# A change to a kernel

A Trainium2 kernel in raw Bass. Each change is traced through the code before it is run; then its result is given, and at the end why.

## The inputs

From the reference program:

~~~python
kernel_name = 'mk_early_fusion_d1_tok_img1024_r4_df84ee'
~~~

The reference program's inputs, by name, type and shape:

~~~text
x: float32 [8, 3, 96, 96]
txt: float32 [8, 512, 256]
L0_tok_W: float32 [256, 768]
L0_tok_b: float32 [256]
L0_tok_cls_token: float32 [1, 1, 256]
L0_tok_pos_embed: float32 [1, 37, 256]
L0_attn_Wq: float32 [256, 256]
L0_attn_bq: float32 [256]
L0_attn_Wk: float32 [256, 256]
L0_attn_bk: float32 [256]
L0_attn_Wv: float32 [256, 256]
L0_attn_bv: float32 [256]
L0_attn_temperature: float32 [16, 1, 1]
L0_ffn_w_gate: float32 [704, 256]
L0_ffn_w_up: float32 [704, 256]
L0_ffn_w_down: float32 [256, 704]
~~~

## The kernel

This version passes the check below. Parts that the changes do not touch are left out, as marked.

~~~python
from collections import namedtuple
from contextlib import ExitStack
import concourse.bass as bass
from concourse import mybir
ALU = mybir.AluOpType
ACT = mybir.ActivationFunctionType
F32 = mybir.dt.float32
BF16 = mybir.dt.bfloat16
U32 = mybir.dt.uint32
AX_X = mybir.AxisListType.X
P = 128
EPS = 1e-5
GRID = 1.5 * 2.0**22
SHRINK = 1.0 + 2.0**-21
BLOCK = 16
EXPONENT = 0x7F800000
Tile = namedtuple("Tile", "i t turn rows parity first_row images")
Quad = namedtuple("Quad", "g u slot turn")
def ready(eng, sem, count):
    if isinstance(count, int) and count <= 0:
        return
    eng.wait_ge(sem, count)
def apart(eng, always):
    eng.wait_ge(always, 1)
def fusion_kernel(nc, x, txt, tok_w, tok_b, tok_cls, tok_pos, wq, bq, wk, bk, wv, bv, temperature,
                  w_gate, w_up, w_down, out):
    B, C, IMG, _ = x.shape
    _, T_TXT, D = txt.shape
    N_TOK = tok_pos.shape[1]
    PATCH = 16
    NPH = IMG // PATCH
    T = N_TOK + T_TXT
    H = temperature.shape[0]
    DH = D // H
    FF = w_gate.shape[0]
    KC_IN = C * PATCH * PATCH // P
    DC = D // P
    FC = (FF + P - 1) // P
    F_LAST = FF - (FC - 1) * P
    IMAGES = 3
    TOK_TILES = (B + IMAGES - 1) // IMAGES
    TXT_PER = T_TXT // P
    TILES = TOK_TILES + B * TXT_PER
    UNROLL = 4
    assert T_TXT % P == 0 and TXT_PER == UNROLL and PATCH * PATCH * C == KC_IN * P
    QH = 4
    QUADS = H // QH
    NQ = B * QUADS
    QR = QH * DH
    CH = T // P
    TAIL = T - CH * P
    TPAD = CH * P + 64
    QPAD = (CH + 1) * P
    TERMS_K = [0, 0, 0, 1, 1, 2]
    TERMS_V = [0, 1, 2, 0, 1, 0]
    NTERM = len(TERMS_K)
    NT = CH * QH + QH // 2
    SLOTS = 3
    PIECES = CH + 1
    assert QUADS == UNROLL and TAIL <= 64 and NT % SLOTS == 0 and NTERM * DH <= P
    qkv_s = nc.dram_tensor("qkv_scratch", [3, B * T, D], F32, kind="Internal").ap()
    split_s = nc.dram_tensor("split_scratch", [2, 3, B * D, T], BF16, kind="Internal").ap()
    attn_s = nc.dram_tensor("attn_scratch", [B * D, T], F32, kind="Internal").ap()
# ... lines 64 to 67 left out
    def tile_at(b, k):
        base = b * UNROLL
        i = TOK_TILES + base + k
        if isinstance(b, int) and i < TOK_TILES:
            images = min(IMAGES, B - IMAGES * i)
            return Tile(i, None, None, images * N_TOK, i % 2, None, range(IMAGES * i, IMAGES * i + images))
        row = (b + k // UNROLL) * T + N_TOK + P * (k % UNROLL)
        return Tile(i, base + k, b * (UNROLL // 2) + k // 2 + 1, P, (TOK_TILES + k) % 2, row, None)
    def tok_images(parity):
        return sum(min(IMAGES, B - IMAGES * i) for i in range(parity, TOK_TILES, 2))
    def run_steps(eng, stages):
        lags = [lag for lag, _ in stages]
        lo, hi = min(lags), max(lags)
        b0 = max(1, -(-max(0, -lo) // UNROLL))
        b1 = (TILES - TOK_TILES - UNROLL - hi) // UNROLL + 1
        b1 = min(b1, B)
        def step(b, k, static):
            for lag, stage in stages:
                if not static or 0 <= TOK_TILES + UNROLL * b + k + lag < TILES:
                    stage(tile_at(b, k + lag))
        for s in range(-hi, TOK_TILES + UNROLL * b0):
            step(0, s - TOK_TILES, True)
        with eng.Fori(b0, b1) as b:
            for k in range(UNROLL):
                step(b, k, False)
        for s in range(TOK_TILES + UNROLL * b1, TILES - lo):
            step(0, s - TOK_TILES, True)
    def run_quads(eng, body):
        def batch(b):
            for u in range(QUADS):
                body(lambda n, u=u: quad_at(b, u + n))
        batch(0)
        with eng.Fori(1, B - 1) as b:
            batch(b)
        batch(B - 1)
    def quad_at(b, k):
        return Quad(b * QUADS + k, k % QUADS, k % 2, b * (QUADS // 2) + k // 2 + 1)
    def number(q):
        return q.g if isinstance(q.g, int) else NQ // 2
    WQ, XQ, HQ, QS = 10, 11, 8, QH + 2
    CONSTS = 5
    REGION = 21600
    with ExitStack() as ctx:
        def sb(name, shape, dt=F32):
            return ctx.enter_context(nc.sbuf_tensor(name, shape, dt))
        def sem(name):
            return ctx.enter_context(nc.semaphore(name))
        ps = ctx.enter_context(nc.psum_tensor("ps", [P, 8 * 512], F32))
        def bank(n, rows, a, b, base=0):
            return ps[base:base + rows, 512 * n + a:512 * n + b]
# ... lines 118 to 136 left out
        qs = sb("q_scaled", [P, 2, PIECES, QH, 32])
# ... lines 138 to 142 left out
        def part(*shape, rows=P):
            n = 1
            for s in shape:
                n *= s
            ap = region[0:rows, at[0]:at[0] + n]
            at[0] += n
            assert at[0] <= REGION
            names = "abcde"[:len(shape)]
            if len(shape) > 1:
                ap = ap.rearrange(f"p ({' '.join(names)}) -> p {' '.join(names)}",
                                  **{names[k]: shape[k] for k in range(1, len(shape))})
            return ap
        GP = 88
        GA = FF // GP
# ... lines 157 to 204 left out
        c_out = part(2, D)
        x_in, tokw_in, maps_in, gate_in, up_in, down_in, wqkv_in, bqkv_in, temp_in = (
            sem(n) for n in ("x_in", "tokw_in", "maps_in", "gate_in", "up_in", "down_in", "wqkv_in", "bqkv_in",
                             "temp_in"))
        txt_in = sem("txt_in")
        const_set, ident_set, grid_set = sem("const_set"), sem("ident_set"), sem("grid_set")
        x_ordered = sem("x_ordered")
        x_turned, x_moved, tokw_turned, tokw_moved = (
            sem(n) for n in ("x_turned", "x_moved", "tokw_turned", "tokw_moved"))
        tok_mm, tok_add = sem("tok_mm"), sem("tok_add")
        wq_steps, w_turned, w_moved = sem("wq_steps"), sem("w_turned"), sem("w_moved")
        a_stat, a_rstd, a_norm, a_turned, a_moved, a_mm, a_add = (
            sem(n) for n in ("a_stat", "a_rstd", "a_norm", "a_turned", "a_moved", "a_mm", "a_add"))
        a_stored = [sem(f"a_stored{k}") for k in range(2)]
        a_stored_tok = [sem(f"a_stored_tok{k}") for k in range(2)]
        heads_in = [sem(f"heads_in{k}") for k in range(2)]
        split_steps = sem("split_steps")
        split_out = [sem(f"split_out{k}") for k in range(2)]
        stack_in = [sem(f"stack_in{k}") for k in range(2)]
        s_done, max_done, exp_done, rz_done, qs_done, av_done, o_moved, q_turned, q_moved = (
            sem(n) for n in ("s_done", "max_done", "exp_done", "rz_done", "qs_done", "av_done", "o_moved",
                             "q_turned", "q_moved"))
        o_stored = [sem(f"o_stored{k}") for k in range(2)]
        attn_in = [sem(f"attn_in{k}") for k in range(2)]
        attn_in_tok = sem("attn_in_tok")
        h2_done, c_stat, c_rstd, xq_steps, xq_turned, xq_moved, gu_done, silu_done = (
            sem(n) for n in ("h2_done", "c_stat", "c_rstd", "xq_steps", "xq_turned", "xq_moved", "gu_done",
                             "silu_done"))
        hq_steps, h_scaled, h_grid, h_quant, hq_turned, hq_moved, down_done, final_done = (
            sem(n) for n in ("hq_steps", "h_scaled", "h_grid", "h_quant", "hq_turned", "hq_moved", "down_done",
                             "final_done"))
        out_stored = [sem(f"out_stored{k}") for k in range(2)]
        out_stored_tok = [sem(f"out_stored_tok{k}") for k in range(2)]
        def rows_of(tile, a=0, b=D):
            if isinstance(tile.i, int):
                return hall[0:tile.rows, tile.i * D + a:tile.i * D + b]
            return hall[0:tile.rows, bass.ds(tile.i * D + a, b - a)]
        def image_rows(flat, n):
            return flat[n * T:n * T + N_TOK, :]
        def blocks(ap):
            return ap.rearrange("p (n e) -> p n e", e=BLOCK)
        def spread(ap, rows, n):
            return ap.rearrange("p (n e) -> p n e", e=1).to_broadcast([rows, n, BLOCK])
        def weight_turns(gate, up, down):
            for w in (gate, up):
                for kc in range(DC):
                    for a0 in range(0, GA, 4):
                        yield w[:, kc, a0 * GP:(a0 + 4) * GP], P, 4 * GP
            for kc in range(FC):
                rows = P if kc < FC - 1 else F_LAST
                yield down[0:rows, kc, :], rows, D
        block = ctx.enter_context(nc.Block())
        @block.sync
        def _(sp):
# ... lines 259 to 262 left out
            for k in range(IMAGES):
                r = k * N_TOK
                sp.dma_start(pmap[r:r + N_TOK, :], tok_pos[0, :, :]).then_inc(maps_in, 16)
                sp.dma_start(bmap[r:r + 1, :], tok_cls[0, :, :]).then_inc(maps_in, 16)
                sp.dma_start(bmap[r + 1:r + N_TOK, :], tok_b.partition_broadcast(N_TOK - 1)).then_inc(maps_in, 16)
            sp.dma_start(gate_q, w_gate.rearrange("(a p) k -> p a k", p=GP)).then_inc(gate_in, 16)
            sp.dma_start(up_q, w_up.rearrange("(a p) k -> p a k", p=GP)).then_inc(up_in, 16)
# ... lines 270 to 272 left out
            for n, b in enumerate((bq, bk, bv)):
                sp.dma_start(bqkv[:, n * D:(n + 1) * D], b.partition_broadcast(P)).then_inc(bqkv_in, 16)
            t_cols = temperature.rearrange("(u j) a b -> j (u a b)", j=QH)
            for j in range(QH):
                sp.dma_start(tempc[j * DH:(j + 1) * DH, :], t_cols[j, :].partition_broadcast(DH),
                             allow_slow_non_contiguous=True).then_inc(temp_in, 16)
            for n in range(B):
                c0 = (TOK_TILES + UNROLL * n) * D
                sp.dma_start(hall[:, c0:c0 + UNROLL * D].rearrange("p (j d) -> p j d", j=UNROLL),
                             txt[n, :, :].rearrange("(j p) d -> p j d", p=P)).then_inc(txt_in, 16)
            def store_qkv(tile):
                sp.wait_ge(a_add, tile.i + 1)
                if tile.t is None:
                    for k, n in enumerate(tile.images):
                        sp.dma_start(qkv_s[:, n * T:n * T + N_TOK, :].rearrange("a r c -> r a c"),
                                     qkv_out[k * N_TOK:(k + 1) * N_TOK, tile.parity, :, :]).then_inc(a_stored_tok[tile.parity], 16)
                else:
                    sp.dma_start(qkv_s[:, bass.ds(tile.first_row, P), :].rearrange("a r c -> r a c"),
                                 qkv_out[:, tile.parity, :, :]).then_inc(a_stored[tile.parity], 16)
            run_steps(sp, [(0, store_qkv)])
            def load_heads(q):
                ready(sp, split_steps, 9 * (q.g - 1))
                ready(sp, q_turned, q.g - 1)
                sp.dma_start(qkvh[:, q.slot, :, 0:T], qkv_heads[:, bass.ds(q.g * QR, QR), :].rearrange("a r t -> r a t"))\
                    .then_inc(heads_in[q.slot], 16)
            def store_split(q):
                sp.wait_ge(split_steps, 9 * (q.g + 1))
                sp.dma_start(split_s[:, :, bass.ds(q.g * QR, QR), :].rearrange("a m r t -> r (a m) t"),
                             parts[:, q.slot, :, :, :].rearrange("r a m t -> r (a m) t")).then_inc(split_out[q.slot], 16)
            def load_stacks(q):
                sp.wait_ge(split_out[q.slot], 16 * q.turn)
                ready(sp, s_done, NT * (q.g - 1))
                for n, (a, v) in enumerate(zip(TERMS_K, TERMS_V)):
                    for which, stack, m in ((0, kstack, a), (1, vstack, v)):
                        sp.dma_start(stack[n * DH:(n + 1) * DH, q.slot, :, 0:T],
                                     split_s[which, m, bass.ds(q.g * QR, QR), :].rearrange("(j d) t -> d j t", j=QH))\
                            .then_inc(stack_in[q.slot], 16)
            def store_attn(q):
                sp.wait_ge(o_moved, q.g + 1)
                for j in range(QH):
                    sp.dma_start(attn_s[bass.ds(q.g * QR + j * DH, DH), :], ot[32 * j:32 * j + DH, q.slot, :])\
                        .then_inc(o_stored[q.slot], 16)
            for k in range(2):
                sp.wait_ge(a_stored[k], 16 * (TILES - TOK_TILES) // 2)
                sp.wait_ge(a_stored_tok[k], 16 * tok_images(k))
            sp.wait_ge(const_set, CONSTS)
            load_heads(quad_at(0, 0))
            load_heads(quad_at(0, 1))
            store_split(quad_at(0, 0))
            load_stacks(quad_at(0, 0))
            load_heads(quad_at(0, 2))
            def quad(at):
                q = at(0)
                if number(q) < NQ - 1:
                    store_split(at(1))
                    load_stacks(at(1))
                if number(q) > 0:
                    store_attn(at(-1))
                if number(q) + 3 < NQ:
                    load_heads(at(3))
# ... lines 333 to 339 left out
            def load_attn(tile):
                if tile.t is None:
                    return
                if not isinstance(tile.t, int) or tile.t >= 2:
                    sp.wait_ge(h2_done, tile.i - 1)
                sp.dma_start(at_txt[:, tile.parity, :], attn_rows[bass.ds(tile.first_row, P), :])\
                    .then_inc(attn_in[tile.parity], 16)
            def store_out(tile):
                sp.wait_ge(final_done, tile.i + 1)
                if tile.t is None:
                    for k, n in enumerate(tile.images):
                        sp.dma_start(image_rows(out_rows, n), c_out[k * N_TOK:(k + 1) * N_TOK, tile.parity, :])\
                            .then_inc(out_stored_tok[tile.parity], 16)
                else:
                    sp.dma_start(out_rows[bass.ds(tile.first_row, P), :], c_out[:, tile.parity, :])\
                        .then_inc(out_stored[tile.parity], 16)
# ... lines 356 to 360 left out
        def _(pool):
            pool.memset(ident[:, :], 0.0).then_inc(ident_set, 1)
            pool.wait_ge(ident_set, 1)
            pool.affine_select(out=ident[:, :], in_=ident[:, :], compare_op=ALU.not_equal, fill=1.0,
                               base=0, pattern=[[-1, P]], channel_multiplier=1).then_inc(ident_set, 1)
            pool.memset(half[:, :], -0.5).then_inc(const_set, 1)
            pool.memset(xt_tok[:, :, :, 0:1], 0.0).then_inc(const_set, 1)
            pool.memset(kstack[:, :, :, T:TPAD], 0.0).then_inc(const_set, 1)
            pool.memset(qkvh[:, :, 0, T:QPAD], 0.0).then_inc(const_set, 1)
            pool.memset(qs[:, :, :, :, :], 0.0).then_inc(const_set, 1)
            pool.wait_ge(const_set, CONSTS)
            def project_rstd(tile):
                pool.wait_ge(a_stat, 3 * (tile.i + 1))
                pool.tensor_tensor(rstd[0:tile.rows, tile.parity, :], veps[0:tile.rows, tile.parity, :],
                                   half[0:tile.rows, :], ALU.pow).then_inc(a_rstd, 1)
            run_steps(pool, [(2, project_rstd)])
            def split_op(q, n):
                s = q.slot
                k, v = qkvh[:, s, 1, 0:T], qkvh[:, s, 2, 0:T]
                kp, vp = parts[:, s, 0, :, :], parts[:, s, 1, :, :]
                base = 9 * q.g
                if n == 1:
                    pool.wait_ge(heads_in[s], 16 * q.turn)
                    ready(pool, split_out[s], 16 * (q.turn - 1))
                    ready(pool, split_steps, base)
                    apart(pool, ident_set)
                    pool.tensor_scalar(kts, k, tempc[:, q.u:q.u + 1], 1.0, ALU.mult, ALU.mult)\
                        .then_inc(split_steps, 1)
                elif n == 2:
                    pool.tensor_scalar(kp[:, 0, :], k, tempc[:, q.u:q.u + 1], 1.0, ALU.mult, ALU.mult)\
                        .then_inc(split_steps, 1)
                elif n == 3:
                    pool.wait_ge(split_steps, base + 2)
                    pool.tensor_tensor(rest, kts, kp[:, 0, :], ALU.subtract).then_inc(split_steps, 1)
                elif n == 4:
                    pool.wait_ge(split_steps, base + 3)
                    apart(pool, ident_set)
                    pool.tensor_scalar(kp[:, 1, :], rest, 1.0, 0.0, ALU.mult, ALU.add).then_inc(split_steps, 1)
                elif n == 5:
                    pool.wait_ge(split_steps, base + 4)
                    pool.tensor_tensor(kp[:, 2, :], rest, kp[:, 1, :], ALU.subtract).then_inc(split_steps, 1)
                elif n == 6:
                    pool.tensor_scalar(vp[:, 0, :], v, 1.0, 0.0, ALU.mult, ALU.add).then_inc(split_steps, 1)
                elif n == 7:
                    pool.wait_ge(split_steps, base + 6)
                    pool.tensor_tensor(rest, v, vp[:, 0, :], ALU.subtract).then_inc(split_steps, 1)
                elif n == 8:
                    pool.wait_ge(split_steps, base + 7)
                    apart(pool, ident_set)
                    pool.tensor_scalar(vp[:, 1, :], rest, 1.0, 0.0, ALU.mult, ALU.add).then_inc(split_steps, 1)
                elif n == 9:
                    pool.wait_ge(split_steps, base + 8)
                    pool.tensor_tensor(vp[:, 2, :], rest, vp[:, 1, :], ALU.subtract).then_inc(split_steps, 1)
            def scale_q(q, c):
                s = q.slot
                pool.wait_ge(q_moved, q.g + 1)
                pool.wait_ge(rz_done, PIECES * q.g + c + 1)
                if c < CH:
                    pool.tensor_tensor(
                        qs[:, s, c, :, 0:DH], qt[:, s, c, :].rearrange("p (j d) -> p j d", j=QH),
                        rz[:, s, QH * c:QH * c + QH].rearrange("p (j d) -> p j d", d=1).to_broadcast([P, QH, DH]),
                        ALU.mult).then_inc(qs_done, 1)
                else:
                    for odd in range(2):
                        lo = 64 * odd
                        pool.wait_ge(qs_done, QS * q.g + CH + odd)
                        q_pair = qt[lo:lo + TAIL, s, c + odd, :].rearrange("p (j o d) -> p j o d", o=2, d=DH)
                        o_pair = qs[lo:lo + TAIL, s, c, :, 0:DH].rearrange("p (j o) d -> p j o d", o=2)
                        pool.tensor_tensor(
                            o_pair[:, :, odd, :], q_pair[:, :, odd, :],
                            rz[lo:lo + TAIL, s, QH * CH:NT].rearrange("p (j d) -> p j d", d=1)
                            .to_broadcast([TAIL, QH // 2, DH]), ALU.mult).then_inc(qs_done, 1)
                    pool.wait_ge(qs_done, QS * (q.g + 1))
                    apart(pool, ident_set)
            pool.wait_ge(temp_in, 16 * QH)
            for k in range(2):
                for n in range(1, 10):
                    split_op(quad_at(0, k), n)
            def quad(at):
                q = at(0)
                more = number(q) + 2 < NQ
                def split(*ns):
                    if more:
                        for n in ns:
                            split_op(at(2), n)
                if number(q) > 0:
                    scale_q(at(-1), 3)
                split(1, 2)
                if number(q) > 0:
                    scale_q(at(-1), 4)
                split(3)
                scale_q(q, 0)
                split(4, 5)
                scale_q(q, 1)
                split(6, 7)
# ... lines 456 to 460 left out
            def residual(tile):
                if tile.t is None:
                    pool.wait_ge(attn_in_tok, 16 * B)
                    attn = at_tok[0:tile.rows, tile.i, :]
                else:
                    pool.wait_ge(attn_in[tile.parity], 16 * tile.turn)
                    attn = at_txt[:, tile.parity, :]
                pool.tensor_tensor(rows_of(tile), rows_of(tile), attn, ALU.add).then_inc(h2_done, 1)
            def feed_rstd(tile):
                pool.wait_ge(c_stat, 3 * (tile.i + 1))
                pool.tensor_tensor(rstd[0:tile.rows, tile.parity, :], veps[0:tile.rows, tile.parity, :],
                                   half[0:tile.rows, :], ALU.pow).then_inc(c_rstd, 1)
            def h_normed(tile):
                m, s = tile.rows, tile.parity
                pool.wait_ge(hq_steps, HQ * tile.i + 5)
                pool.tensor_tensor(blocks(h_n[0:m, :]), blocks(h_h[0:m, :]),
                                   spread(h_small[0:m, 1, :], m, FF // BLOCK), ALU.mult).then_inc(h_scaled, 1)
            def h_quantised(tile):
                m, s = tile.rows, tile.parity
                pool.wait_ge(hq_steps, HQ * (tile.i + 1))
                ready(pool, hq_turned, tile.i - 1)
                pool.tensor_tensor(blocks(h_q[0:m, s, :]), blocks(h_t[0:m, :]),
                                   spread(h_sc[0:m, s, :], m, FF // BLOCK), ALU.mult).then_inc(h_quant, 1)
            run_steps(pool, [(0, h_normed), (4, feed_rstd), (5, residual), (0, h_quantised)])
        @block.scalar
        def _(act):
# ... lines 487 to 502 left out
            def move_normed(tile):
                act.wait_ge(a_turned, tile.i + 1)
                ready(act, a_mm, tile.i - 1)
                act.activation(a_xt[:, tile.parity, :, 0:tile.rows],
                               bank(tile.parity, P, 0, DC * P).rearrange("p (a m) -> p a m", a=DC)[:, :, 0:tile.rows],
                               ACT.Copy).then_inc(a_moved, 1)
            run_steps(act, [(1, move_normed)])
            def quad(at):
                q = at(0)
                for n in range(NT):
                    act.wait_ge(max_done, NT * q.g + n + 1)
                    if number(q) > 0:
                        act.wait_ge(av_done, PIECES * (q.g - 1) + n // QH + 1)
                    act.activation(pt[:, n, :], ps[:, 1024 * (n % SLOTS):1024 * (n % SLOTS) + T], ACT.Exp,
                                   bias=negmax[:, q.slot, n:n + 1], accum_out=zsum[:, q.slot, n:n + 1])\
                        .then_inc(exp_done, 1)
            run_quads(act, quad)
            def silu(tile):
                m = tile.rows
                act.wait_ge(gu_done, tile.i + 1)
                ready(act, hq_steps, HQ * (tile.i - 1) + 1)
                act.activation(h_silu[0:m, :], bank(0, m, 0, FF), ACT.Silu).then_inc(silu_done, 1)
            def h_steps_of(tile):
                m = tile.rows
                act.wait_ge(hq_steps, HQ * tile.i + 6)
                act.activation(h_e[0:m, :], h_e[0:m, :], ACT.Relu, bias=neg_grid[0:m, :], scale=GRID)\
                    .then_inc(h_grid, 1)
            def move_xq(tile):
                act.wait_ge(xq_turned, tile.i + 1)
                ready(act, gu_done, tile.i - 1)
                act.activation(c_xt[:, tile.parity, :, 0:tile.rows],
                               bank(4, P, 0, DC * P).rearrange("p (a m) -> p a m", a=DC)[:, :, 0:tile.rows],
                               ACT.Copy).then_inc(xq_moved, 1)
            def move_hq(tile):
                m, s = tile.rows, tile.parity
                act.wait_ge(hq_turned, tile.i + 1)
                ready(act, down_done, tile.i - 1)
                act.activation(c_ht[:, s, 0:FC - 1, 0:m],
                               bank(5, P, 0, (FC - 1) * P).rearrange("p (a m) -> p a m", a=FC - 1)[:, :, 0:m],
                               ACT.Copy).then_inc(hq_moved, 1)
                act.activation(c_ht[0:F_LAST, s, FC - 1, 0:m], bank(5, F_LAST, (FC - 1) * P, (FC - 1) * P + m),
                               ACT.Copy).then_inc(hq_moved, 1)
            run_steps(act, [(-2, move_hq), (1, move_xq), (0, silu), (0, h_steps_of)])
        @block.tensor
        def _(pe):
            pe.wait_ge(ident_set, 2)
            pe.wait_ge(x_ordered, NPH)
            nb = B * NPH
            for kc in range(KC_IN):
# ... lines 552 to 578 left out
            pe.wait_ge(tok_add, 2 * TOK_TILES)
            for turn, src in enumerate((gate_q, up_q)):
                pe.wait_ge(wq_steps, WQ * (turn + 1))
                for kc in range(DC):
                    for a0 in range(0, GA, 4):
                        ready(pe, w_moved, n - 3)
                        for a in range(4):
                            mm = pe.transpose(bank(n % 4, P, a * GP, (a + 1) * GP),
# ... lines 587 to 590 left out
            for kc in range(FC):
                rows = P if kc < FC - 1 else F_LAST
                ready(pe, w_moved, n - 3)
                for a in range(DC):
                    mm = pe.transpose(bank(n % 4, rows, a * P, (a + 1) * P),
# ... lines 596 to 598 left out
            pe.wait_ge(w_moved, n)
            def turn_normed(tile):
                m = tile.rows
                pe.wait_ge(a_norm, tile.i + 1)
                ready(pe, a_moved, tile.i - 1)
                for a in range(DC):
                    mm = pe.transpose(bank(tile.parity, P, a * P, a * P + m),
                                      a_xn[0:m, tile.parity, a * P:(a + 1) * P], ident[0:m, 0:m])
                mm.then_inc(a_turned, 1)
            def project_qkv(tile):
                m, first = tile.rows, 2 + 2 * tile.parity
                pe.wait_ge(a_moved, tile.i + 1)
                ready(pe, a_add, tile.i - 1)
                for a in range(DC):
                    for c0, c1 in ((0, 512), (512, 3 * D)):
                        mm = pe.matmul(bank(first, m, c0, c1), a_xt[:, tile.parity, a, 0:m], wqkv[:, a, c0:c1],
                                       start=(a == 0), stop=(a == DC - 1))
                mm.then_inc(a_mm, 1)
            pe.wait_ge(wqkv_in, 48)
            run_steps(pe, [(1, turn_normed), (0, project_qkv)])
            def turn_q(q):
                pe.wait_ge(heads_in[q.slot], 16 * q.turn)
                ready(pe, o_moved, q.g - 1)
                s = q.slot
                apart(pe, x_ordered)
                for c in range(PIECES + 1):
                    t0 = c * P if c < PIECES else CH * P - 64
                    mm = pe.transpose(bank(7, P, P + c * QR, P + (c + 1) * QR), qkvh[:, s, 0, t0:t0 + P],
                                      ident[0:QR, 0:QR])
                mm.then_inc(q_turned, 1)
            def scores(q, n):
                s, slot = q.slot, n % SLOTS
                if n == 0:
                    pe.wait_ge(stack_in[s], 16 * 2 * NTERM * q.turn)
                ready(pe, exp_done, NT * q.g + n - SLOTS + 1)
                if n < CH * QH:
                    tiles = [(n % QH, n // QH * P, P, 0)]
                else:
                    tiles = [(2 * (n - CH * QH) + odd, CH * P, 64, 64 * odd) for odd in range(2)]
                for j, t0, rows, base in tiles:
                    for s0, s1 in ((0, 512), (512, T)):
                        mm = pe.matmul(bank(2 * slot, rows, s0, s1, base), kstack[:, s, j, t0:t0 + rows],
                                       vstack[:, s, j, s0:s1], start=True, stop=True)
                mm.then_inc(s_done, 1)
            def weighted(q, c):
                s = q.slot
                pe.wait_ge(qs_done, QS * q.g + (c + 1 if c < CH else QS))
                if c == 0:
                    ready(pe, o_moved, q.g)
                    if number(q) < NQ - 1:
                        pe.wait_ge(q_moved, q.g + 2)
                if c == CH:
                    apart(pe, x_ordered)
                for s0, s1 in ((0, 512), (512, T)):
                    for j in range(QH):
                        lo, k, n = (0, P, QH * c + j) if c < CH else (64 * (j % 2), TAIL, QH * CH + j // 2)
                        mm = pe.matmul(bank(6, 32, s0, s1, 32 * j), qs[lo:lo + k, s, c, j, :],
                                       pt[lo:lo + k, n, s0:s1], start=(c == 0), stop=(c == CH))
                mm.then_inc(av_done, 1)
            pe.wait_ge(a_add, TILES)
            pe.wait_ge(const_set, CONSTS)
            turn_q(quad_at(0, 0))
            def quad(at):
                q = at(0)
                for n in range(NT):
                    scores(q, n)
                    if n == 3 and number(q) > 0:
                        weighted(at(-1), 3)
                    if n == 6 and number(q) > 0:
                        weighted(at(-1), 4)
                    if n == 9 and number(q) < NQ - 1:
                        turn_q(at(1))
                    if n in (11, 14, 17):
                        weighted(q, (n - 11) // 3)
# ... lines 673 to 675 left out
            def turn_xq(tile):
                m = tile.rows
                pe.wait_ge(xq_steps, XQ * (tile.i + 1))
                ready(pe, xq_moved, tile.i)
                for a in range(DC):
                    mm = pe.transpose(bank(4, P, a * P, a * P + m), c_xq[0:m, tile.parity, a * P:(a + 1) * P],
                                      ident[0:m, 0:m])
                mm.then_inc(xq_turned, 1)
            def gate_up(tile):
                m = tile.rows
                pe.wait_ge(xq_moved, tile.i + 1)
                ready(pe, hq_steps, HQ * (tile.i - 1) + 1)
                for a in range(DC):
                    for w, first in ((wg_t, 0), (wu_t, 2)):
                        for c0, c1 in ((0, 512), (512, FF)):
                            mm = pe.matmul(bank(first, m, c0, c1), c_xt[:, tile.parity, a, 0:m], w[:, a, c0:c1],
                                           start=(a == 0), stop=(a == DC - 1))
                mm.then_inc(gu_done, 1)
            def turn_hq(tile):
                m = tile.rows
                pe.wait_ge(h_quant, tile.i + 1)
                ready(pe, hq_moved, 2 * tile.i)
                for a in range(FC):
                    k = P if a < FC - 1 else F_LAST
                    mm = pe.transpose(bank(5, k, a * P, a * P + m), h_q[0:m, tile.parity, a * P:a * P + k],
                                      ident[0:m, 0:m])
                mm.then_inc(hq_turned, 1)
            def down(tile):
                m = tile.rows
                pe.wait_ge(hq_moved, 2 * (tile.i + 1))
                ready(pe, final_done, tile.i)
                for a in range(FC):
                    k = P if a < FC - 1 else F_LAST
                    mm = pe.matmul(bank(7, m, 0, D), c_ht[0:k, tile.parity, a, 0:m], wd_t[0:k, a, :],
                                   start=(a == 0), stop=(a == FC - 1))
                mm.then_inc(down_done, 1)
            pe.wait_ge(o_moved, NQ)
            run_steps(pe, [(-2, turn_hq), (1, turn_xq), (0, gate_up), (-2, down)])
        @block.vector
        def _(dve):
            dve.memset(neg_grid[:, :], -GRID).then_inc(grid_set, 1)
            dve.wait_ge(x_in, 16 * B)
            for w in range(NPH):
                dve.tensor_copy(xcol[:, w, :, :, :].rearrange("b c p q -> b (c p) q"),
                                xrow[:, :, :, w * PATCH:(w + 1) * PATCH].rearrange("b c p q -> b (c p) q"))\
                    .then_inc(x_ordered, 1)
            dve.wait_ge(maps_in, 16 * 3 * IMAGES)
            for i in range(TOK_TILES):
                tile = tile_at(0, i - TOK_TILES)
# ... lines 725 to 731 left out
            for k, (w3, rows, arrived) in enumerate(((gate_q, GP, gate_in), (up_q, GP, up_in), (down_q, P, down_in))):
# ... lines 733 to 738 left out
                dve.wait_ge(arrived, 16)
                ready(dve, wq_steps, base)
                dve.tensor_reduce(amax, blocks(w), AX_X, ALU.max, apply_absolute_value=True).then_inc(wq_steps, 1)
                dve.wait_ge(wq_steps, base + 1)
                dve.tensor_scalar(sc, amax, 1.0 / 6.0, 1e-12, ALU.mult, ALU.max).then_inc(wq_steps, 1)
                dve.wait_ge(wq_steps, base + 2)
                dve.tensor_scalar(amax, sc, SHRINK, None, ALU.mult).then_inc(wq_steps, 1)
                dve.wait_ge(wq_steps, base + 3)
                dve.reciprocal(inv, amax).then_inc(wq_steps, 1)
                dve.wait_ge(wq_steps, base + 4)
                dve.tensor_tensor(blocks(wn), blocks(w), spread(inv, rows, nb), ALU.mult).then_inc(wq_steps, 1)
                dve.wait_ge(wq_steps, base + 5)
                dve.tensor_scalar(we.bitcast(U32), wn.bitcast(U32), EXPONENT, None, ALU.bitwise_and)\
                    .then_inc(wq_steps, 1)
                dve.wait_ge(wq_steps, base + 6)
                dve.tensor_scalar(we, we, 1.0, GRID, ALU.max, ALU.mult).then_inc(wq_steps, 1)
                dve.wait_ge(wq_steps, base + 7)
                dve.tensor_tensor(wt, we, wn, ALU.add).then_inc(wq_steps, 1)
                dve.wait_ge(wq_steps, base + 8)
                dve.tensor_tensor(wt, wt, we, ALU.subtract).then_inc(wq_steps, 1)
                dve.wait_ge(wq_steps, base + 9)
                dve.tensor_tensor(blocks(w), blocks(wt), spread(sc, rows, nb), ALU.mult).then_inc(wq_steps, 1)
            def moments(tile, count):
                m, s = tile.rows, tile.parity
                dve.bn_stats(stats[0:m, s, :], rows_of(tile)).then_inc(count, 1)
                dve.wait_ge(count, 3 * tile.i + 1)
                apart(dve, maps_in)
                dve.bn_aggr(mv[0:m, s, :], stats[0:m, s, :]).then_inc(count, 1)
                dve.wait_ge(count, 3 * tile.i + 2)
                dve.tensor_scalar(veps[0:m, s, :], mv[0:m, s, 1:2], EPS, None, ALU.add).then_inc(count, 1)
            def project_moments(tile):
                if tile.t is not None and isinstance(tile.t, int) and tile.t == 0:
                    dve.wait_ge(txt_in, 16 * B)
                moments(tile, a_stat)
            def project_norm(tile):
                m, s = tile.rows, tile.parity
                dve.wait_ge(a_rstd, tile.i + 1)
                ready(dve, a_turned, tile.i - 1)
                dve.tensor_scalar(a_xn[0:m, s, :], rows_of(tile), mv[0:m, s, 0:1], rstd[0:m, s, :],
                                  ALU.subtract, ALU.mult).then_inc(a_norm, 1)
            def project_add(tile):
                m, s = tile.rows, tile.parity
                dve.wait_ge(a_mm, tile.i + 1)
                if tile.t is None:
                    if tile.i == 2:
                        dve.wait_ge(a_stored_tok[s], 16 * IMAGES)
                else:
                    if isinstance(tile.t, int) and tile.t < 2:
                        dve.wait_ge(a_stored_tok[s], 16 * tok_images(s))
                    else:
                        dve.wait_ge(a_stored[s], 16 * (tile.turn - 1))
                dve.tensor_tensor(qkv_out[0:m, s, :, :].rearrange("p a c -> p (a c)"),
                                  bank(2 + 2 * s, m, 0, 3 * D), bqkv[0:m, :], ALU.add).then_inc(a_add, 1)
            dve.wait_ge(bqkv_in, 48)
            run_steps(dve, [(2, project_moments), (1, project_norm), (0, project_add)])
            def maximum(q, n):
                dve.wait_ge(s_done, NT * q.g + n + 1)
                slot = n % SLOTS
                dve.tensor_reduce(negmax[:, q.slot, n:n + 1], ps[:, 1024 * slot:1024 * slot + T], AX_X, ALU.max,
                                  negate=True).then_inc(max_done, 1)
            def invert(q, c):
                a, b = QH * c, min(QH * c + QH, NT)
                dve.wait_ge(exp_done, NT * q.g + b)
                dve.reciprocal(rz[:, q.slot, a:b], zsum[:, q.slot, a:b]).then_inc(rz_done, 1)
            def move_q(q):
                dve.wait_ge(q_turned, q.g + 1)
                ready(dve, qs_done, QS * (q.g - 1))
                dve.tensor_copy(qt[:, q.slot, :, :].rearrange("p c r -> p (c r)"),
                                bank(7, P, P, P + (PIECES + 1) * QR)).then_inc(q_moved, 1)
            def move_o(q):
                dve.wait_ge(av_done, PIECES * (q.g + 1))
                ready(dve, o_stored[q.slot], 16 * QH * (q.turn - 1))
                dve.tensor_copy(ot[:, q.slot, :], ps[:, 6 * 512:6 * 512 + T]).then_inc(o_moved, 1)
            move_q(quad_at(0, 0))
            def quad(at):
                q = at(0)
                for n in range(NT):
                    maximum(q, n)
                    if n == 0 and number(q) > 0:
                        invert(at(-1), 3)
                    if n == 2 and number(q) > 0:
                        invert(at(-1), 4)
                    if n in (6, 10, 14):
                        invert(q, (n - 6) // 4)
                    if n == 7 and number(q) > 0:
                        move_o(at(-1))
                    if n == 10 and number(q) < NQ - 1:
                        move_q(at(1))
            run_quads(dve, quad)
# ... lines 828 to 830 left out
            def feed_moments(tile):
                dve.wait_ge(h2_done, tile.i + 1)
                moments(tile, c_stat)
            def quantise_x(tile):
# ... lines 835 to 838 left out
                dve.wait_ge(c_rstd, tile.i + 1)
                ready(dve, xq_steps, base)
                dve.tensor_scalar(xn, rows_of(tile), mv[0:m, s, 0:1], rstd[0:m, s, :], ALU.subtract, ALU.mult)\
                    .then_inc(xq_steps, 1)
# ... lines 843 to 880 left out
            def h_exponent(tile):
                m = tile.rows
                dve.wait_ge(h_scaled, tile.i + 1)
                dve.tensor_scalar(h_e[0:m, :].bitcast(U32), h_n[0:m, :].bitcast(U32), EXPONENT, None,
                                  ALU.bitwise_and).then_inc(hq_steps, 1)
            def h_round(tile):
                m, base = tile.rows, HQ * tile.i
                dve.wait_ge(h_grid, tile.i + 1)
                ready(dve, h_quant, tile.i)
                dve.scalar_tensor_tensor(h_t[0:m, :], h_e[0:m, :], GRID, h_n[0:m, :], ALU.add, ALU.add)\
                    .then_inc(hq_steps, 1)
                dve.wait_ge(hq_steps, base + 7)
                dve.scalar_tensor_tensor(h_t[0:m, :], h_e[0:m, :], GRID, h_t[0:m, :], ALU.add, ALU.subtract,
                                         reverse1=True).then_inc(hq_steps, 1)
            def final(tile):
                m, s = tile.rows, tile.parity
                dve.wait_ge(down_done, tile.i + 1)
                if tile.t is None:
                    if tile.i == 2:
                        dve.wait_ge(out_stored_tok[s], 16 * IMAGES)
                elif isinstance(tile.t, int) and tile.t < 2:
                    dve.wait_ge(out_stored_tok[s], 16 * tok_images(s))
                else:
                    dve.wait_ge(out_stored[s], 16 * (tile.turn - 1))
                dve.tensor_tensor(c_out[0:m, s, :], bank(7, m, 0, D), rows_of(tile), ALU.add).then_inc(final_done, 1)
            run_steps(dve, [(4, feed_moments), (0, product), (3, quantise_x), (0, h_exponent), (-2, final),
                            (0, h_round)])
_INS = ["x", "txt", "L0_tok_W", "L0_tok_b", "L0_tok_cls_token", "L0_tok_pos_embed", "L0_attn_Wq", "L0_attn_bq",
        "L0_attn_Wk", "L0_attn_bk", "L0_attn_Wv", "L0_attn_bv", "L0_attn_temperature", "L0_ffn_w_gate",
        "L0_ffn_w_up", "L0_ffn_w_down"]
def kernel(**inputs):
# ... lines 912 to 917 left out
    for name in _INS:
        a = _np.ascontiguousarray(inputs[name])
        arrays[f"in_{name}_dram"] = a
        args.append(nc.dram_tensor(f"in_{name}_dram", a.shape, _mybir.dt.from_np(a.dtype), kind="ExternalInput").ap())
    n, t, d = inputs["txt"].shape
    shape = (n, inputs["L0_tok_pos_embed"].shape[1] + t, d)
    args.append(nc.dram_tensor("out_0_dram", shape, _mybir.dt.float32, kind="ExternalOutput").ap())
# ... lines 925 to 928 left out
~~~

## The check

Each version is built for the chip and then run in the instruction-level simulator with its race detector on. The run must end, and the outputs must be finite and agree with the reference within bounds. A version can fail by a data race, a semaphore race, a deadlock, NaN or inf, wrong values, a read of memory that it has not written, or a refusal by the build. The simulator fills memory that was never written with NaN and refuses most reads of bytes that still belong to an earlier tile. The race detector takes semaphore waits and drains, with what follows from them, as order. Queue order serves between TensorE's matmuls and transposes, except in the row-tile case below; on another engine it does not order a compute instruction's write after an earlier compute instruction's read, whatever the distance. It also counts as data races, when nothing orders them, two engines on one PSUM bank and 32-partition quadrant, reads included; two matmuls from different row tiles of one tiling mode into one bank and quadrant; and two Pool instructions in which different Q7 cores both read or both write the same 16 partitions, the cores being counted from each operand's start partition. A wait on an engine's compute instruction covers its earlier compute instructions. Most reads of SBUF or PSUM bytes last written under another tensor's name are refused, padding included.

## Change 1, to the kernel above

~~~diff
--- before.py
+++ after.py
@@ -1,5 +1,6 @@
 from collections import namedtuple
 from contextlib import ExitStack
+from itertools import count
 import concourse.bass as bass
 from concourse import mybir
 ALU = mybir.AluOpType
@@ -14,14 +15,25 @@
 SHRINK = 1.0 + 2.0**-21
 BLOCK = 16
 EXPONENT = 0x7F800000
+NUMBERS = count(1)
 Tile = namedtuple("Tile", "i t turn rows parity first_row images")
 Quad = namedtuple("Quad", "g u slot turn")
-def ready(eng, sem, count):
-    if isinstance(count, int) and count <= 0:
+def ready(eng, sem, target):
+    if isinstance(target, int) and target <= 0:
         return
-    eng.wait_ge(sem, count)
-def apart(eng, always):
-    eng.wait_ge(always, 1)
+    eng.wait_ge(sem, target)
+def wait_apart(eng, always, *waits):
+    if all(isinstance(target, int) for _, target in waits):
+        for sem, target in waits:
+            ready(eng, sem, target)
+        return
+    with ExitStack() as registers:
+        values = [registers.enter_context(eng.register(f"awaited{next(NUMBERS)}")) for _ in waits]
+        for value, (_, target) in zip(values, waits):
+            eng.reg_mov(value, target)
+        eng.wait_ge(always, 1)
+        for value, (sem, _) in zip(values, waits):
+            eng.wait_ge(sem, value)
 def fusion_kernel(nc, x, txt, tok_w, tok_b, tok_cls, tok_pos, wq, bq, wk, bk, wv, bv, temperature,
                   w_gate, w_up, w_down, out):
     B, C, IMG, _ = x.shape
@@ -291,24 +303,22 @@
                                  qkv_out[:, tile.parity, :, :]).then_inc(a_stored[tile.parity], 16)
             run_steps(sp, [(0, store_qkv)])
             def load_heads(q):
-                ready(sp, split_steps, 9 * (q.g - 1))
-                ready(sp, q_turned, q.g - 1)
+                wait_apart(sp, temp_in, (split_steps, 9 * (q.g - 1)), (q_turned, q.g - 1))
                 sp.dma_start(qkvh[:, q.slot, :, 0:T], qkv_heads[:, bass.ds(q.g * QR, QR), :].rearrange("a r t -> r a t"))\
                     .then_inc(heads_in[q.slot], 16)
             def store_split(q):
-                sp.wait_ge(split_steps, 9 * (q.g + 1))
+                wait_apart(sp, temp_in, (split_steps, 9 * (q.g + 1)))
                 sp.dma_start(split_s[:, :, bass.ds(q.g * QR, QR), :].rearrange("a m r t -> r (a m) t"),
                              parts[:, q.slot, :, :, :].rearrange("r a m t -> r (a m) t")).then_inc(split_out[q.slot], 16)
             def load_stacks(q):
-                sp.wait_ge(split_out[q.slot], 16 * q.turn)
-                ready(sp, s_done, NT * (q.g - 1))
+                wait_apart(sp, temp_in, (split_out[q.slot], 16 * q.turn), (s_done, NT * (q.g - 1)))
                 for n, (a, v) in enumerate(zip(TERMS_K, TERMS_V)):
                     for which, stack, m in ((0, kstack, a), (1, vstack, v)):
                         sp.dma_start(stack[n * DH:(n + 1) * DH, q.slot, :, 0:T],
                                      split_s[which, m, bass.ds(q.g * QR, QR), :].rearrange("(j d) t -> d j t", j=QH))\
                             .then_inc(stack_in[q.slot], 16)
             def store_attn(q):
-                sp.wait_ge(o_moved, q.g + 1)
+                wait_apart(sp, temp_in, (o_moved, q.g + 1))
                 for j in range(QH):
                     sp.dma_start(attn_s[bass.ds(q.g * QR + j * DH, DH), :], ot[32 * j:32 * j + DH, q.slot, :])\
                         .then_inc(o_stored[q.slot], 16)
@@ -380,10 +390,8 @@
                 kp, vp = parts[:, s, 0, :, :], parts[:, s, 1, :, :]
                 base = 9 * q.g
                 if n == 1:
-                    pool.wait_ge(heads_in[s], 16 * q.turn)
-                    ready(pool, split_out[s], 16 * (q.turn - 1))
-                    ready(pool, split_steps, base)
-                    apart(pool, ident_set)
+                    wait_apart(pool, ident_set, (heads_in[s], 16 * q.turn), (split_out[s], 16 * (q.turn - 1)),
+                               (split_steps, base))
                     pool.tensor_scalar(kts, k, tempc[:, q.u:q.u + 1], 1.0, ALU.mult, ALU.mult)\
                         .then_inc(split_steps, 1)
                 elif n == 2:
@@ -393,8 +401,7 @@
                     pool.wait_ge(split_steps, base + 2)
                     pool.tensor_tensor(rest, kts, kp[:, 0, :], ALU.subtract).then_inc(split_steps, 1)
                 elif n == 4:
-                    pool.wait_ge(split_steps, base + 3)
-                    apart(pool, ident_set)
+                    wait_apart(pool, ident_set, (split_steps, base + 3))
                     pool.tensor_scalar(kp[:, 1, :], rest, 1.0, 0.0, ALU.mult, ALU.add).then_inc(split_steps, 1)
                 elif n == 5:
                     pool.wait_ge(split_steps, base + 4)
@@ -405,8 +412,7 @@
                     pool.wait_ge(split_steps, base + 6)
                     pool.tensor_tensor(rest, v, vp[:, 0, :], ALU.subtract).then_inc(split_steps, 1)
                 elif n == 8:
-                    pool.wait_ge(split_steps, base + 7)
-                    apart(pool, ident_set)
+                    wait_apart(pool, ident_set, (split_steps, base + 7))
                     pool.tensor_scalar(vp[:, 1, :], rest, 1.0, 0.0, ALU.mult, ALU.add).then_inc(split_steps, 1)
                 elif n == 9:
                     pool.wait_ge(split_steps, base + 8)
@@ -431,7 +437,6 @@
                             rz[lo:lo + TAIL, s, QH * CH:NT].rearrange("p (j d) -> p j d", d=1)
                             .to_broadcast([TAIL, QH // 2, DH]), ALU.mult).then_inc(qs_done, 1)
                     pool.wait_ge(qs_done, QS * (q.g + 1))
-                    apart(pool, ident_set)
             pool.wait_ge(temp_in, 16 * QH)
             for k in range(2):
                 for n in range(1, 10):
@@ -617,10 +622,8 @@
             pe.wait_ge(wqkv_in, 48)
             run_steps(pe, [(1, turn_normed), (0, project_qkv)])
             def turn_q(q):
-                pe.wait_ge(heads_in[q.slot], 16 * q.turn)
-                ready(pe, o_moved, q.g - 1)
+                wait_apart(pe, x_ordered, (heads_in[q.slot], 16 * q.turn), (o_moved, q.g - 1))
                 s = q.slot
-                apart(pe, x_ordered)
                 for c in range(PIECES + 1):
                     t0 = c * P if c < PIECES else CH * P - 64
                     mm = pe.transpose(bank(7, P, P + c * QR, P + (c + 1) * QR), qkvh[:, s, 0, t0:t0 + P],
@@ -642,13 +645,14 @@
                 mm.then_inc(s_done, 1)
             def weighted(q, c):
                 s = q.slot
-                pe.wait_ge(qs_done, QS * q.g + (c + 1 if c < CH else QS))
+                if c == CH:
+                    wait_apart(pe, x_ordered, (qs_done, QS * (q.g + 1)))
+                else:
+                    pe.wait_ge(qs_done, QS * q.g + c + 1)
                 if c == 0:
                     ready(pe, o_moved, q.g)
                     if number(q) < NQ - 1:
                         pe.wait_ge(q_moved, q.g + 2)
-                if c == CH:
-                    apart(pe, x_ordered)
                 for s0, s1 in ((0, 512), (512, T)):
                     for j in range(QH):
                         lo, k, n = (0, P, QH * c + j) if c < CH else (64 * (j % 2), TAIL, QH * CH + j // 2)
@@ -761,8 +765,7 @@
             def moments(tile, count):
                 m, s = tile.rows, tile.parity
                 dve.bn_stats(stats[0:m, s, :], rows_of(tile)).then_inc(count, 1)
-                dve.wait_ge(count, 3 * tile.i + 1)
-                apart(dve, maps_in)
+                wait_apart(dve, maps_in, (count, 3 * tile.i + 1))
                 dve.bn_aggr(mv[0:m, s, :], stats[0:m, s, :]).then_inc(count, 1)
                 dve.wait_ge(count, 3 * tile.i + 2)
                 dve.tensor_scalar(veps[0:m, s, :], mv[0:m, s, 1:2], EPS, None, ALU.add).then_inc(count, 1)
~~~

### Trace

1. The hunks in order.
 - Imports: adds `from itertools import count`.
 - Module level: adds `NUMBERS = count(1)`, renames the last parameter of `ready`, removes `apart`, and adds `wait_apart` (registers, `reg_mov`, one wait on an always-met semaphore, then register waits).
 - SP: `load_heads`, `store_split`, `load_stacks` and `store_attn` use `wait_apart` with `temp_in`; semaphores `split_steps`, `q_turned`, `split_out`, `s_done`, `o_moved`.
 - Pool: `split_op` n = 1, 4, 8 use `wait_apart` with `ident_set`; `scale_q` loses its trailing `apart`.
 - PE: `turn_q` and `weighted` at `c == CH` use `wait_apart` with `x_ordered`.
 - DVE: `moments` uses it with `maps_in` before `bn_aggr`.
 No buffer, bank, shape or compute operand changes.

2. Names. `count` is now also a module name, while `moments(tile, count)` has a parameter `count` that is a semaphore. Does the call `(count, 3 * tile.i + 1)` pick the wrong one? The parameter shadows the module name inside `moments`. `NUMBERS` is bound before use. `ready` now tests and waits on `target`, consistently. No printed line still calls `apart`: the old calls were in `split_op` (three), `scale_q`, `turn_q`, `weighted` and `moments`, and all seven are replaced or removed. Lines left out could hold another, which cannot be seen.

3. Static branch of `wait_apart`. For batch 0, q.g = 0: `load_heads` has targets 9*(0-1) = -9 and -1, both skipped as before. `load_heads(quad_at(0, 2))` has 9 and 1, both waited for as before. `store_split` at g = 0 waits 9; `load_stacks` at g = 0 waits split_out[0] >= 16 and skips s_done at -18 (NT is 4*4+2 = 18 if CH = 4). Formerly plain `wait_ge` calls now pass through `ready`; could one of them have a target of zero or less and be lost? The smallest are 9, 16*1, o_moved 1, heads_in 16, base + 3 = 3, base + 7 = 7, QS*1 and 3*0+1 = 1. All are positive, so nothing is lost. The static branch leaves out the always-met wait; its effect on order is the subject of step 5.

4. Dynamic branch. `Fori(1, B - 1)` gives g = 4b + k. Are the targets of one call ever mixed, int and expression? `quad_at` makes g and turn from the same b, so they are both int or both expressions. Middle trip b = 2, u = 1: `store_split(at(1))` has k = 2, g = 10, slot 0, turn 2*2+1+1 = 6. Its wait is 9*11 = 99; `load_stacks` then waits split_out[0] >= 96 and s_done >= 18*9 = 162, the same as before. With u = 0 and `at(-1)`: g = 7, slot 1, turn 4 + (-1) + 1 = 4, and `store_attn` waits o_moved >= 8. Last batch, b = B - 1, is static, with the guards `number(q) + 3 < NQ` unchanged. For `weighted(at(-1), 4)` the target QS*(g+1) equals the old QS*g + QS.

5. The always-met waits. Does SP's `wait_ge(temp_in, 1)` meet a semaphore whose increments are still running? `temp_in` gets four DMAs of 16, so a wait of 1 made early could be met by different ones: that would be a semaphore race. On SP it occurs only with expression targets, that is, inside the Fori. Before it, batch 0 ran `store_split` statically with split_steps >= 9 and more. Pool issues the first split_steps increment only after `pool.wait_ge(temp_in, 16 * QH)`, value 64. So all four increments happen before SP's first wait, through Pool. The DMA page of the Trainium skill says that only the full count tells that data has landed; no data rests on the value 1 here. This suspicion ends on the Pool wait.

6. The same test elsewhere. Pool waited for ident_set >= 1 at its start, and its second increment is ordered by `const_set`'s later wait on Pool's own later instructions. PE waited `x_ordered` >= NPH. DVE waited `maps_in` >= 16*3*IMAGES before any `moments`. Dynamic trips of each come after these lines, and none of the three semaphores is incremented again in printed code.

7. Data order on Pool. n = 1 overwrites `kts`, and `tempc` is read. Waits kept: heads_in, split_out at turn - 1, split_steps at base. For g = 6: turn = 4, heads_in[0] >= 64, split_out[0] >= 48, split_steps >= 54. n = 4 reads `rest` written by n = 3 on the same engine: split_steps >= base + 3 remains, just before the instruction. n = 8 keeps base + 7. The GPSIMD page of the Trainium skill says consecutive Pool instructions are no barrier between cores; these semaphore waits still carry that order.

8. `scale_q` tail. The removed `apart(pool, ident_set)` followed `pool.wait_ge(qs_done, QS * (q.g + 1))`, which stays. The next Pool item is split(3), with its own wait. The removed wait was on a semaphore already met, so it ordered nothing.

9. PE. `turn_q` keeps heads_in and o_moved ahead of the transposes into bank 7. At g = 9: slot 1, turn 5, heads_in[1] >= 80 and o_moved >= 8. `weighted` at c = 0 keeps `o_moved` and `q_moved`. At c = CH the only wait was qs_done, and it is retained before bank 6 is written.

10. DVE. `bn_aggr` reads `stats` from `bn_stats` on the same engine. The VectorE page of the Trainium skill warns that the drain does not make such a read safe, and the wait count >= 3i + 1 stays. With expression i, the register holds 3i + 1 and is waited on after the maps_in wait.

11. Registers. Could a register be reused before its wait reads it? The ExitStack closes only after the last `eng.wait_ge(sem, value)` is emitted, and a later `reg_mov` on that engine's stream follows the wait. Each `reg_mov` is emitted inside the loop body, so the value is rewritten every trip. Bass warns that a value built straight from a register goes stale unless made by `snap()`; here the register itself is the operand and no expression is built from it. At most three registers are live per call, and they are released on exit. Names differ through `NUMBERS`. Whether `wait_ge` takes a bare register and `reg_mov` an expression on every engine is not settled by the printed lines, and the Trainium skill does not say. That remains a build risk.

12. Cycles. Every wait target is unchanged and the order of waits within a stage is unchanged; the added waits are met already, so no new cycle arises.

13. Weighing. No order is lost and no semaphore value moves. The riskiest new access is SP's `wait_ge(temp_in, 1)` in the loop, closed by `pool.wait_ge(temp_in, 16 * QH)` ahead of the first split_steps increment. The remaining risk is a build refusal over the register operands. The forecast is a pass.

Verdict before the run: it passes the check (chance of passing: 80 in 100).

### Result

The version passed the check.

## Why change 1 passed

A near version failed with a data race:

~~~text
RaceCondition: Single-core race (core 0)
READ(q_scaled) without proper synchronization with prior op WRITE(q_scaled) which is Pool instruction #69, but this READ is only synchronized with Pool instructions through #56.
Prior Instruction I-998 :  PL TensorTensor wait:S[rz_done]>=1 out=[dt.float32@q_scaled_set:[[1280, 128], [32, 4], [1, 16]]] in=[dt.float32@q_t_set:[[768, 128], [1, 64]], dt.float32@z_inv_set:[[36, 128], [1, 4], [0, 16]]] op=AluOpType.mult  update:S[qs_done]++1
[cut]
~~~

From that version to this one (the hunks that bear on the fault; 10 others are left out):

~~~diff
--- before.py
+++ after.py
@@ -644,5 +647,7 @@
                 s = q.slot
                 if c == CH:
-                    wait_apart(pe, qs_done, QS * q.g + (c + 1 if c < CH else QS), x_ordered)
+                    wait_apart(pe, x_ordered, (qs_done, QS * (q.g + 1)))
+                else:
+                    pe.wait_ge(qs_done, QS * q.g + c + 1)
                 if c == 0:
                     ready(pe, o_moved, q.g)
~~~

The place most easily broken is `weighted`, where one wait was split by `c`. The `c == CH` arm waits through `wait_apart(pe, x_ordered, (qs_done, QS * (q.g + 1)))`. The arm `else: pe.wait_ge(qs_done, QS * q.g + c + 1)` keeps the wait for c = 0 to 3, so each group of matmuls follows the `scale_q` write of its own piece of `qs`.

The near version had only the `c == CH` arm. Its message names an unordered read of `q_scaled` against a Pool write with `S[rz_done]>=1` and an output over 128 partitions, 4 heads and 16 columns. That is `scale_q(q, 0)` at q.g = 0, since PIECES * 0 + 0 + 1 = 1. The reading instruction is cut off. In the printed code only the matmuls of `weighted(q, 0)` read that piece, and the only wait left in `weighted` there is `q_moved` >= 2, which says nothing about `qs_done`. The new `else` requires `qs_done` >= 1 there. The rule is the check's, and the message shows a breach of it: a read needs waits or drains, or what follows from them, to order it after the write. The skill's overview likewise says engines synchronize only through semaphores.

In the other calls, `wait_apart` keeps every data wait with its old target. Its extra wait on SP, `temp_in` >= 1, follows `pool.wait_ge(temp_in, 16 * QH)` through `split_steps`, so all four increments come before it.

On a chip. No chip run of this version is shown, and a pass in the simulator leaves that open.

The trace in hindsight. The forecast was right. Step 13 decided it, on waits kept and on the `temp_in` chain of step 5. The place nearest to failure, the `else` in `weighted` for c below CH, was never examined: step 9 lists only `o_moved` and `q_moved` at c = 0.
Step 9 is false in "At c = CH the only wait was qs_done": the old code also waited there on `x_ordered`, two waits.
Step 12 is false in "the order of waits within a stage is unchanged": in `turn_q`, in the loop, `x_ordered` came third and now comes first.
Step 3 is false in "its effect on order is the subject of step 5": step 5 examines only the waits added on SP in the loop, and no step examines the always-met waits that the static branch drops.
The pass settles step 11's doubt whether the build takes registers in `wait_ge` and expressions in `reg_mov`. Steps 2 and 6 rested partly on left-out lines.

To carry over. When a wait shared by all values of an index is moved into a helper called for one value only, check that every other value still reaches a wait with its old target before the read.
